# A change to a kernel

A Trainium2 kernel in raw Bass. Each change is traced through the code before it is run; then its result is given, and at the end why.

## The inputs

From the reference program:

~~~python
kernel_name = 'mk_gnn_ffn_d1_gnn_r8_b2bea6'
~~~

The reference program's inputs, by name, type and shape:

~~~text
x: float32 [1250, 512]
src: int32 [20000]
dst: int32 [20000]
edge_attr_64: float32 [20000, 64]
L0_gnn_W1: float32 [1088, 512]
L0_gnn_b1: float32 [512]
L0_gnn_W2: float32 [512, 512]
L0_gnn_b2: float32 [512]
L0_gnn_W3: float32 [1024, 512]
L0_gnn_b3: float32 [512]
L0_gnn_W4: float32 [512, 512]
L0_gnn_b4: float32 [512]
L0_gnn_gamma: float32 [512]
L0_gnn_beta: float32 [512]
L0_ffn_gate_weight: float32 [16, 512]
L0_ffn_w1: float32 [16, 256, 512]
L0_ffn_w2: float32 [16, 512, 256]
~~~

## The kernel

This version passes the check below. Parts that the changes do not touch are left out, as marked.

~~~python
from contextlib import ExitStack
import concourse.bass as bass
from concourse import mybir
F32 = mybir.dt.float32
F32R = mybir.dt.float32r
I32 = mybir.dt.int32
ALU = mybir.AluOpType
ACT = mybir.ActivationFunctionType
AX_X = mybir.AxisListType.X
NODES, HID, EDGES, EDIM = 1250, 512, 20000, 64
EXPERTS, FFN = 16, 256
P = 128
# ... lines 13 to 15 left out
KC = HID // P
EP = 125
EJ = EDGES // EP
TILES = 2 * ((EDGES + 2 * P - 1) // (2 * P))
ROWS = TILES * P
# ... lines 21 to 26 stand in the diff
X_MAX = 20.75
EXP_LN_SET = "natural_log_exp_and_others"
NO_NODE = 1 << 20
# ... lines 30 to 32 left out
assert EP == NB
assert TILES % 2 == 0 and PAIRS % 2 == 1
assert VISITS >= (EDGES + P - 1) // P + BLOCKS - 1 and RING >= BLOCKS - 1 + 4
# ... lines 36 to 46 left out
def f32(ap):
    return ap.bitcast(F32)
# ... lines 49 to 64 left out
def gnn_ffn_kernel(nc, x, src, dst, edge_attr, W1, b1, W2, b2, W3, b3, W4, b4, gamma, beta, gate_w, w1, w2, out):
    top = ExitStack()
    with top:
# ... lines 68 to 76 left out
        def sb(name, shape, dt, ctx=top):
            return ctx.enter_context(nc.sbuf_tensor(name, shape, dt))
        ident = sb("ident", [P, P], F32)
# ... lines 80 to 82 left out
        bias_at = nc.sbuf_base
# ... lines 84 to 89 left out
        node_ctx = ExitStack()
        xn_all = sb("xn_all", [NB, BLOCKS, HID], F32, node_ctx)
        w_raw = sb("w_raw", [P, 2 * KC, HID], F32, node_ctx)
# ... lines 93 to 101 stand in the diff
        block_i = sb("block_i", [P, VISITS], I32, edge_ctx)
# ... lines 103 to 108 stand in the diff
        node_phase(nc, locals())
        node_ctx.close()
        ffn_phase(nc, locals())
def prologue(nc, T):
    x, src, dst, edge_attr = T["x"], T["src"], T["dst"], T["edge_attr"]
    W1, W2 = T["W1"], T["W2"]
    ident, ones, minus_r, plus_r, bias_r = T["ident"], T["ones"], T["minus_r"], T["plus_r"], T["bias_r"]
    eps_col, half_col, agg, tri = T["eps_col"], T["half_col"], T["agg"], T["tri"]
    W2h, W2l, Wch, Wcl = T["W2h"], T["W2l"], T["Wch"], T["Wcl"]
    slot_i, block_i, dloc, iota_n = T["slot_i"], T["block_i"], T["dloc"], T["iota_n"]
    w1_raw, w1h, w1l = T["w_raw"], T["w1h"], T["w1l"]
    xn_all, src_table, dst_table = T["xn_all"], T["src_table"], T["dst_table"]
    ea_scr, idx_scr, dst_scr = T["ea_scr"], T["idx_scr"], T["dst_scr"]
    ctx, sems = ExitStack(), []
    with ctx:
        def sb(name, shape, dt):
            return ctx.enter_context(nc.sbuf_tensor(name, shape, dt))
# ... lines 126 to 188 left out
        S = {n: sem(n) for n in names}
# ... lines 190 to 231 left out
        def _(pool):
# ... lines 233 to 254 left out
            for k in range(KC + KC // 2, 2 * KC):
                pool.wait_ge(S["w1_hi"], k + 1)
                nc.gpsimd.tensor_tensor(w1l[:, k, :], w1_raw[:, k, :], f32(w1h[:, k, :]), ALU.subtract).then_inc(S["w1_dst_lo"], 1)
# ... lines 258 to 292 left out
            def step(i, c):
                t, k, _ = item(i, c)
                if within(t, BLOCKS) and not first_tiles(t):
                    pool.wait_ge(S["xn_ready"], t + 1)
                    need(pool, S["xt_tr"], t - 1)
                    nc.gpsimd.tensor_copy(xn_op[0:NB, k, :], xn_all[:, bass.ds(t, 1), :].rearrange("p a d -> p (a d)")).then_inc(S["op_ready"], 1)
# ... lines 299 to 318 left out
        def _(act):
# ... lines 320 to 332 left out
            def step(i, c):
                t, k, _ = item(i, c)
                if within(t, BLOCKS):
                    act.wait_ge(S["xt_tr"], t + 1)
                    need(act, S["b_ready"], t - 1)
                    nc.scalar.activation(xTh[:, k, :], ps_t[:, k, 0:KC * NE], ACT.Copy).then_inc(S["xT_hi"], 1)
                if isinstance(i, int) and c == 0:
                    act.wait_ge(S["bias_in"], 64)
                    nc.scalar.activation(bias_hi[:, 0, :], bias_raw[:, 0, :], ACT.Copy).then_inc(S["bias_hi_ready"], 1)
                    w1_hi(1)
                if isinstance(i, int) and c == 1:
                    nc.scalar.activation(bias_hi[:, 1:, :], bias_raw[:, 1:, :], ACT.Copy).then_inc(S["bias_hi_ready"], 1)
                t, k, used = item(i, c - 1)
                if within(t, BLOCKS):
                    act.wait_ge(S["a_ready"], t + 1)
                    need(act, a_stored[k], used * 32)
                    nc.scalar.activation(tabs[:, k, 0, :], ps_a[0:NB, k, :], ACT.Copy).then_inc(S["a_out"], 1)
                if isinstance(i, int) and c == 3:
                    act.wait_ge(S["w2_in"], 16)
                    nc.scalar.activation(W2h[:], w2_raw, ACT.Copy).then_inc(S["edge_hi"], 1)
                    act.wait_ge(S["wc_in"], 32)
                    nc.scalar.activation(Wch[:], wc_raw[:], ACT.Copy).then_inc(S["edge_hi"], 1)
            steps(act, step, 0, BLOCKS, 4, BLOCKS - 1)
        @block.vector
        def _(dve):
# ... lines 358 to 371 left out
            def normalised(first, end):
                for t in range(first, end):
                    nc.vector.tensor_scalar(xn_all[:, t, :], x_raw[0:NB, t, :], mv[:, t, 0:1], rs[:, 2, t:t + 1], ALU.subtract, ALU.mult).then_inc(S["xn_ready"], 1)
            normalised(0, 2)
            dve.wait_ge(S["const"], 1)
            for t in range(2):
                nc.vector.tensor_scalar(xn_op[0:NB, t, :], x_raw[0:NB, t, :], mv[:, t, 0:1], rs[:, 2, t:t + 1], ALU.subtract, ALU.mult).then_inc(S["op_ready"], 1)
            c.inc(nc.vector.tensor_copy(plus_r[:], ones[0:2, :]))
            c.inc(nc.vector.tensor_scalar(minus_r[:], ones[:], -1.0, None, ALU.mult))
            for k in range(KC):
                dve.wait_ge(S["w1_hi"], k + 1)
                nc.vector.tensor_tensor(w1l[:, k, :], w1_raw[:, k, :], f32(w1h[:, k, :]), ALU.subtract).then_inc(S["w1_lo"], 1)
# ... lines 384 to 443 left out
            def places():
                unsorted = dve.value_load(flag_i[0:1, 0:1], min_val=0, max_val=EDGES)
                with dve.If(unsorted > 0):
# ... lines 447 to 451 left out
                    nc.vector.tensor_tensor(rank[:, 0:BLOCKS, :], rank[:, 1:BLOCKS + 1, :], rank[:, 0:BLOCKS, :], ALU.subtract).then_inc(S["rank_step"], 1)
                    nc.vector.tensor_tensor(below[:, 0:BLOCKS, :], below[:, 1:BLOCKS + 1, :], below[:, 0:BLOCKS, :], ALU.subtract).then_inc(S["rank_step"], 1)
# ... lines 454 to 463 left out
            def step(i, c):
                t, k, _ = item(i, c)
                if within(t, BLOCKS):
                    dve.wait_ge(S["xT_hi"], t + 1)
                    nc.vector.tensor_tensor(xTl[:, k, :], ps_t[:, k, 0:KC * NE], f32(xTh[:, k, :]), ALU.subtract).then_inc(S["xT_lo"], 1)
                if isinstance(i, int) and c == 0:
                    bias_rows(0, 1, 1)
                    for w in range(KC, KC + KC // 2):
                        dve.wait_ge(S["w1_hi"], w + 1)
                        nc.vector.tensor_tensor(w1l[:, w, :], w1_raw[:, w, :], f32(w1h[:, w, :]), ALU.subtract).then_inc(S["w1_dst_lo"], 1)
# ... lines 474 to 497 left out
        def _(pe):
            pe.wait_ge(S["const"], 1)
            def step(i, c):
                t, k, _ = item(i, c)
                if within(t, BLOCKS):
                    pe.wait_ge(S["op_ready"], t + 1)
                    need(pe, S["xT_lo"], t - 1)
                    for q in range(KC):
                        ins = nc.tensor.transpose(ps_t[:, k, q * NE:(q + 1) * NE], xn_op[:, k, q * P:(q + 1) * P], ident[0:NE, 0:NE])
# ... lines 507 to 532 left out
            for n, rows in enumerate(VISIT_PARTS):
                ins = nc.tensor.transpose(ps_m[0:rows, 128 + n:129 + n], tile_f[0:1, n * P:n * P + rows], ident[0:1, 0:1])
# ... lines 535 to 537 left out
            for n, rows in enumerate(VISIT_PARTS):
                ins = nc.tensor.transpose(ps_m[:, 256 + n * P:256 + n * P + rows], vdst_f[0:rows, n, :], ident[0:rows, 0:rows])
# ... lines 540 to 542 left out
def edge_phase(nc, T):
    W2h, W2l, Wch, Wcl = T["W2h"], T["W2l"], T["Wch"], T["Wcl"]
    ident, minus_r, bias_r, half_col, iota_n = T["ident"], T["minus_r"], T["bias_r"], T["half_col"], T["iota_n"]
# ... lines 546 to 552 stand in the diff
            return ctx.enter_context(nc.sbuf_tensor(name, shape, dt))
        def sem(name):
            sems.append(nc.alloc_semaphore(name))
            return sems[-1]
        def over_w3h(name, shape, part):
            return nc.alloc_sbuf_tensor_at(name, shape, F32, offset=T["w3h_at"] + part * HID * 4)
# ... lines 559 to 565 stand in the diff
        def half_of(w, first):
            return w[:, first:first + KC, :].rearrange("p a n -> p (a n)").rearrange("p (s d e) -> p s d e", s=2, d=KC)
# ... lines 568 to 573 stand in the diff
            return [sem(f"{name}{k}") for k in range(n)]
# ... lines 575 to 581 stand in the diff
        FIRST, LAST = -5, SUMS + 4
        def exists(p):
            return 0 <= p < PAIRS
# ... lines 585 to 594 left out
        act_parts = {PAIRS: (0, 1, 2, 3), PAIRS + 1: (4, 5, 6, 7)}
        dve_parts = {PAIRS + 4: (0,), PAIRS + 5: (1,), PAIRS + 6: (2,), PAIRS + 7: (3,)}
        pool_parts = {PAIRS + 3: (4, 5, 6, 7)}
        hi_order = act_parts[PAIRS] + act_parts[PAIRS + 1]
        @block.sync
        def _(sp):
            for s in range(FIRST, LAST + 1):
                p = s + 5
                if exists(p):
                    k = p % IN
                    if p >= IN:
                        sp.wait_ge(*loaded(both_gath, GA, p - IN, 32))
                        sp.wait_ge(S["eaT_ps"], p - IN + 1)
                    edges = slice(p * E2, (p + 1) * E2)
                    sp.dma_start(idx_sl[:, k], idx_scr[edges, :].rearrange("(j p) r -> p j r", p=P)).then_inc(idx_in[k], 16)
                    for half in range(2):
                        sp.dma_start(ea_sl[:, k, :, half * EDIM:(half + 1) * EDIM], ea_scr[edges, :].rearrange("(j p) d -> p j d", p=P)).then_inc(ea_in[k], 16)
# ... lines 612 to 617 stand in the diff
                p = s + 2
                if exists(p):
                    k = p % GA
                    pool.wait_ge(*loaded(idx_in, IN, p, 16))
                    if p >= GA:
                        pool.wait_ge(S["gath_read"], p - GA + 1)
                    for j in range(2):
                        pool.indirect_dma_start(out=gath[:, k, j, :], out_offset=None, in_=src_table[:, :],
                                                in_offset=bass.IndirectOffsetOnAxis(ap=idx_sl[:, p % IN, j, 0:1], axis=0)).then_inc(src_gath[k], 16)
                p = s + 1
                if exists(p):
                    k = p % GA
                    pool.wait_ge(*loaded(src_gath, GA, p, 32))
                    for j in range(2):
                        pool.indirect_dma_start(out=gath[:, k, j, :], out_offset=None, in_=dst_table[:, :],
                                                in_offset=bass.IndirectOffsetOnAxis(ap=idx_sl[:, p % IN, j, 1:2], axis=0),
                                                compute_op=ALU.add).then_inc(both_gath[k], 16)
                p = s - 4
                if exists(p):
                    pool.wait_ge(S["msg_hi_ready"], p + 1)
                    need(pool, S["sum_ps"], ring_free(p))
                    nc.gpsimd.tensor_tensor(msg_lo[:, ring(p)][:, 1], act2[:, p % A2, 1], f32(msg_hi[:, ring(p)][:, 1]), ALU.subtract).then_inc(S["msg_lo1_ready"], 1)
                for w in pool_parts.get(s, ()):
# ... lines 641 to 646 stand in the diff
            for s in range(FIRST, LAST + 1):
                p, g, n = s, s - 2, s + 1
                a1, a2 = act1[:, p % 2], act2[:, g % A2]
# ... lines 650 to 654 left out
                if exists(g):
                    act.wait_ge(S["lin2_ps"], g + 1)
                    if g >= A2:
                        act.wait_ge(S["msg_lo0_ready"], g - A2 + 1)
                        act.wait_ge(S["msg_lo1_ready"], g - A2 + 1)
                    nc.scalar.activation(a2, ps_2[:, g % 2], ACT.Exp, scale=-1.0).then_inc(S["exp2"], 1)
# ... lines 661 to 665 left out
                if exists(n):
# ... lines 667 to 669 left out
                    nc.scalar.activation(eaT[:, n % 2, :], ps_1[:, n % 2, 0, :], ACT.Copy).then_inc(S["eaT_hi"], 1)
# ... lines 671 to 673 left out
                if exists(g):
                    act.wait_ge(S["inc2"], g + 1)
                    nc.scalar.activation(a2, a2, ACT.Square).then_inc(S["sq2"], 1)
                if exists(g):
                    act.wait_ge(S["sq2"], g + 1)
                    nc.scalar.activation(a2, a2, ACT.Ln, bias=half_col[:], scale=0.5).then_inc(S["ln2"], 1)
                if exists(g):
                    act.wait_ge(S["ln2"], g + 1)
                    nc.scalar.activation(a2, a2, ACT.Exp, scale=-1.0).then_inc(S["quot2"], 1)
                for w in act_parts.get(s, ()):
                    act.wait_ge(S["w3_in"], 16)
# ... lines 685 to 690 stand in the diff
                return dve.value_load(block_i[0:1, p * 2 + j:p * 2 + j + 1], min_val=0, max_val=BLOCKS - 1)
            def add_sums(p, j, b):
                row = agg[:, bass.ds(b, 1), :].rearrange("p a d -> p (a d)")
                dve.wait_ge(S["sum_ps"], p + 1)
                if p * 2 + j > 0:
                    dve.wait_ge(S["summed"], p * 2 + j)
                nc.vector.tensor_tensor(row, row, sums(p)[0:NB, j, :], ALU.add).then_inc(S["summed"], 1)
            for s in range(FIRST, LAST + 1):
                p, r, g, f, m, o = s, s - 1, s - 2, s - 3, s - 4, s - 5
                a1, h, a2, a3, a4 = act1[:, p % 2], act1[:, r % 2], act2[:, g % A2], act2[:, f % A2], act2[:, m % A2]
                if exists(p):
                    dve.wait_ge(S["eaT_hi"], p + 1)
                    nc.vector.tensor_tensor(eaT[EDIM:, p % 2, :], ps_1[EDIM:, p % 2, 0, :], f32(eaT[EDIM:, p % 2, :]), ALU.subtract).then_inc(S["eaT_lo"], 1)
                if visited(o):
                    add_sums(o, 1, second)
                if exists(r):
                    dve.wait_ge(S["quot1"], r + 1)
                    nc.vector.scalar_tensor_tensor(out=h, in0=h, scalar=1.0, in1=ps_1[:, r % 2],
                                                   op0=ALU.subtract, op1=ALU.mult).then_inc(S["h_ready"], 1)
                if visited(f):
                    if f >= OH:
                        dve.wait_ge(S["sum_ps"], f - OH + 1)
                    nc.vector.tensor_tensor(onehot[:, f % OH], iota_n[:].unsqueeze(1).to_broadcast([P, 2, NE]),
                                            dloc[:, 2 * f:2 * f + 2].unsqueeze(2).to_broadcast([P, 2, NE]), ALU.is_equal).then_inc(S["onehot_ready"], 1)
                if exists(m):
                    dve.wait_ge(S["msg_hi_ready"], m + 1)
                    need(dve, S["sum_ps"], ring_free(m))
                    nc.vector.tensor_tensor(msg_lo[:, ring(m)][:, 0], a4[:, 0], f32(msg_hi[:, ring(m)][:, 0]), ALU.subtract).then_inc(S["msg_lo0_ready"], 1)
                if exists(r):
                    dve.wait_ge(S["h_ready"], r + 1)
                    if r >= 2:
                        dve.wait_ge(S["lin2_ps"], r - 1)
                    nc.vector.tensor_copy(hTh[:, r % 2], h).then_inc(S["h_hi"], 1)
                if exists(f):
                    dve.wait_ge(S["quot2"], f + 1)
                    nc.vector.scalar_tensor_tensor(out=a3, in0=a3, scalar=1.0, in1=ps_2[:, f % 2],
                                                   op0=ALU.subtract, op1=ALU.mult).then_inc(S["msg_ready"], 1)
# ... lines 728 to 734 left out
                if exists(r):
                    dve.wait_ge(S["h_hi"], r + 1)
                    nc.vector.tensor_tensor(hTl[:, r % 2], h, f32(hTh[:, r % 2]), ALU.subtract).then_inc(S["h_lo"], 1)
                if visited(m):
                    second = visit_block(m, 1)
                if exists(g):
                    dve.wait_ge(S["exp2"], g + 1)
                    nc.vector.tensor_scalar(a2, a2, EXP_MAX, 1.0, ALU.min, ALU.add).then_inc(S["inc2"], 1)
                if exists(f):
                    need(dve, S["sum_ps"], ring_free(f))
                    dve.wait_ge(S["msg_ready"], f + 1)
                    nc.vector.tensor_copy(msg_hi[:, ring(f)], a3).then_inc(S["msg_hi_ready"], 1)
                for w in dve_parts.get(s, ()):
                    dve.wait_ge(S["lin2_ps"], PAIRS)
                    dve.wait_ge(S["w3_hi"], hi_order.index(w) + 1)
                    nc.vector.tensor_tensor(w3l[:, w, :], w_raw[:, w, :], f32(w3h[:, w, :]), ALU.subtract).then_inc(S["w3_lo"], 1)
        @block.tensor
        def _(pe):
# ... lines 753 to 769 left out
            for s in range(FIRST, LAST + 1):
# ... lines 771 to 775 left out
                if exists(p):
                    pe.wait_ge(*loaded(both_gath, GA, p, 32))
                    pe.wait_ge(S["eaT_lo"], p + 1)
                    gathered_bank(p, 0)
                    if p >= 5:
                        pe.wait_ge(S["summed"], (p - 4) * 2)
                    gathered_bank(p, 1).then_inc(S["gath_read"], 1)
# ... lines 783 to 790 left out
                if exists(g):
                    lo_tile(g, 1).then_inc(S["lin2_ps"], 1)
                if visited(m):
                    pe.wait_ge(S["onehot_ready"], m + 1)
                    pe.wait_ge(S["msg_lo0_ready"], min(m + 1, PAIRS))
                    pe.wait_ge(S["msg_lo1_ready"], min(m + 1, PAIRS))
                    pe.wait_ge(S["h_ready"], min(m + 4, PAIRS))
                    o = sums(m)
                    for j in range(2):
                        for lo, part in enumerate((msg_hi, msg_lo)):
                            ins = nc.tensor.matmul(o[0:NE, j, :], onehot[:, m % OH, j, :], part[:, bass.ds(slots[j], 1), :].rearrange("p a n -> p (a n)"),
                                                   start=lo == 0, stop=lo == 1)
                    ins.then_inc(S["sum_ps"], 1)
                if exists(r):
                    if r >= 2:
                        pe.wait_ge(S["msg_ready"], r - 1)
                    pe.wait_ge(S["h_hi"], r + 1)
                    hi_tile(r, 1)
                if exists(n):
                    pe.wait_ge(*loaded(ea_in, IN, n, 32))
                    if n >= 2:
                        pe.wait_ge(S["h_ready"], n - 1)
                    if n >= 5:
                        pe.wait_ge(S["summed"], (n - 5) * 2 + 1)
                    for j in range(2):
# ... lines 816 to 821 stand in the diff
    ident, minus_r, plus_r, bias_r = T["ident"], T["minus_r"], T["plus_r"], T["bias_r"]
    half_col, eps_col, agg, xn_all = T["half_col"], T["eps_col"], T["agg"], T["xn_all"]
    w_raw, w3h, w3l = T["w_raw"], T["w3h"], T["w3l"]
    x1_all, lg, xl_scr = T["x1_all"], T["lg"], T["xl_scr"]
    E = EXPERTS
    KK = 2 * KC
    ctx = ExitStack()
    with ctx:
        def sb(name, shape, dt=F32):
            return ctx.enter_context(nc.sbuf_tensor(name, shape, dt))
        def pb(name, shape):
# ... lines 833 to 842 stand in the diff
        catTl = sb("catTl", [P, 2, KK * NE], F32R)
        u = sb("u", [NE, 2, HID])
        uTh = sb("uTh", [P, 2, KC * NE], F32R)
        uTl = sb("uTl", [P, 2, KC * NE], F32R)
        y = sb("y", [NB, 2, HID])
        gate = sb("gate", [E, HID])
        gateT = sb("gateT", [P, KC, 2, E], F32R)
        xlTh = sb("xlTh", [P, KC * NE], F32R)
        xlTl = sb("xlTl", [P, KC * NE], F32R)
        xl_op = sb("xl_op", [NE, 2, HID])
# ... lines 853 to 864 stand in the diff
        xl_stored = [sem(f"xl_stored{k}") for k in range(2)]
        block = ctx.enter_context(nc.Block())
        def first_tile(t):
            return isinstance(t, int) and t == 0
        FIRST, LAST, LO, HI = -1, BLOCKS + 4, 5, BLOCKS - 2
# ... lines 870 to 878 stand in the diff
                z, kz, _ = item(i, c - 3)
                if within(z, BLOCKS):
# ... lines 881 to 892 left out
        def _(pool):
            nc.gpsimd.memset(cat_op[:, 1], 0.0).then_inc(S["zeroed"], 1)
            nc.gpsimd.memset(xl_op[:], 0.0).then_inc(S["zeroed"], 1)
            pool.wait_ge(S["zeroed"], 2)
            def step(i, c):
                t, k, _ = item(i, c + 1)
                if within(t, BLOCKS) and not first_tile(t):
                    need(pool, S["cat_ps"], t - 1)
                    nc.gpsimd.tensor_copy(cat_op[0:NB, k, 0:HID], xn_all[:, bass.ds(t, 1), :].rearrange("p a d -> p (a d)"))
# ... lines 902 to 908 stand in the diff
        @block.scalar
        def _(act):
# ... lines 911 to 918 stand in the diff
                act.wait_ge(S[ready], t * 2 + 1)
                nc.scalar.activation(rs[:, n, 1:2], rs[:, n, 0:1], ACT.Exp, scale=-0.5).then_inc(S[ready], 1)
            def step(i, c):
# ... lines 922 to 925 left out
                if within(v, BLOCKS):
                    act.wait_ge(S["uT_ps"], v + 1)
                    need(act, S["out_ps"], v - 1)
                    nc.scalar.activation(uTh[:, kv, :], ps_v[:, 0:KC * NE], ACT.Copy).then_inc(S["uT_hi"], 1)
                t, k, _ = item(i, c)
                n, kn, _ = item(i, c + 1)
                if within(n, BLOCKS):
                    act.wait_ge(S["cat_ps"], n + 1)
# ... lines 934 to 942 stand in the diff
                if within(t, BLOCKS):
                    act.wait_ge(S["exp"], t + 1)
                    nc.scalar.activation(u[0:NB, k, :], u[0:NB, k, :], ACT.Square, bias=1.0).then_inc(S["sq"], 1)
                z, _, _ = item(i, c - 4)
                if within(z, BLOCKS):
                    act.wait_ge(S["xlT_ps"], z + 1)
                    need(act, S["lg_ps"], z)
                    nc.scalar.activation(xlTh[:], ps_x[:, 0:KC * NE], ACT.Copy).then_inc(S["xlT_hi"], 1)
                if within(t, BLOCKS):
                    act.wait_ge(S["sq"], t + 1)
                    nc.scalar.activation(u[0:NB, k, :], u[0:NB, k, :], ACT.Ln, bias=half_col[0:NB, :], scale=0.5).then_inc(S["ln"], 1)
                    act.wait_ge(S["ln"], t + 1)
                    nc.scalar.activation(u[0:NB, k, :], u[0:NB, k, :], ACT.Exp, scale=-1.0).then_inc(S["quot"], 1)
                if within(p, BLOCKS):
                    act.wait_ge(S["x1_ready"], p + 1)
                    nc.scalar.activation(x1_all[:, bass.ds(p, 1), :].rearrange("p a d -> p (a d)"), y[:, kp, :], ACT.Copy).then_inc(S["x1_done"], 1)
                    rstd(1, p, "var_x", "rstd_x")
            steps(act, step, FIRST, LAST, LO, HI)
        @block.vector
        def _(dve):
# ... lines 963 to 972 stand in the diff
            def step(i, c):
                def link(name, m, ins):
# ... lines 975 to 984 left out
                def logits():
                    l, _, _ = item(i, c - 5)
                    if within(l, BLOCKS):
                        dve.wait_ge(S["lg_ps"], l + 1)
                        nc.vector.tensor_copy(lg[:, bass.ds(l, 1), :].rearrange("p a e -> p (a e)"), ps_x[0:NB, 0:2 * E]).then_inc(S["lg_out"], 1)
                def xl_lo():
                    w, _, _ = item(i, c - 4)
                    if within(w, BLOCKS):
                        dve.wait_ge(S["xlT_hi"], w + 1)
                        nc.vector.tensor_tensor(xlTl[:], ps_x[:, 0:KC * NE], f32(xlTh[:]), ALU.subtract).then_inc(S["xlT_lo"], 1)
                p, kp, _ = item(i, c - 2)
                yk = y[:, kp, :]
                if within(p, BLOCKS):
                    dve.wait_ge(S["out_ps"], p + 1)
                    nc.vector.tensor_tensor(yk, xn_all[:, bass.ds(p, 1), :].rearrange("p a d -> p (a d)"), ps_o[0:NB, kp, :], ALU.subtract).then_inc(S["y_ready"], 1)
# ... lines 1000 to 1008 left out
                if within(z, BLOCKS):
# ... lines 1010 to 1012 left out
                    nc.vector.tensor_scalar(xl_op[0:NB, kz, :], y[:, kz, :], mv[:, 1, 0:1], rs[:, 1, 2:3], ALU.subtract, ALU.mult).then_inc(S["xl_ready"], 1)
                if within(p, BLOCKS):
                    dve.wait_ge(S["var_y"], p + 1)
                    nc.vector.scalar_tensor_tensor(out=yk, in0=yk, scalar=mv[:, 0, 0:1], in1=gamma_b[0:NB, :], op0=ALU.subtract, op1=ALU.mult).then_inc(S["y_scaled"], 1)
                v, kv, _ = item(i, c - 1)
                if within(v, BLOCKS):
                    dve.wait_ge(S["uT_hi"], v + 1)
                    nc.vector.tensor_tensor(uTl[:, kv, :], ps_v[:, 0:KC * NE], f32(uTh[:, kv, :]), ALU.subtract).then_inc(S["uT_lo"], 1)
# ... lines 1021 to 1023 left out
                if within(n, BLOCKS):
                    dve.wait_ge(S["cat_hi"], n + 1)
                    nc.vector.tensor_tensor(catTl[:, kn, :].rearrange("p (a n) -> p a n", a=2), ps_c[:, :, 0:KC * NE],
# ... lines 1027 to 1035 stand in the diff
                    nc.vector.tensor_scalar(u[0:NB, k, :], ps_u[0:NB, k, :], X_MAX, None, ALU.min).then_inc(S["bounded"], 1)
                if not within(t, BLOCKS) and not tail:
                    xl_lo()
# ... lines 1039 to 1051 left out
                if within(t, BLOCKS):
                    dve.wait_ge(S["quot"], t + 1)
                    nc.vector.scalar_tensor_tensor(out=u[0:NB, k, :], in0=u[0:NB, k, :], scalar=1.0, in1=ps_u[0:NB, k, :],
                                                   op0=ALU.subtract, op1=ALU.mult).then_inc(S["u_ready"], 1)
# ... lines 1056 to 1066 stand in the diff
                def lin(first, end):
                    for q in range(first, end):
                        hi, lo = catTh[:, k, q * NE:(q + 1) * NE], catTl[:, k, q * NE:(q + 1) * NE]
# ... lines 1070 to 1073 left out
                if within(t, BLOCKS):
                    pe.wait_ge(S["cat_lo"], t + 1)
# ... lines 1076 to 1079 left out
                if within(v, BLOCKS):
                    pe.wait_ge(S["u_ready"], v + 1)
                    need(pe, S["uT_lo"], v)
                    for q in range(KC):
                        ins = nc.tensor.transpose(ps_v[:, q * NE:(q + 1) * NE], u[:, kv, q * P:(q + 1) * P], ident[0:NE, 0:NE])
                    ins.then_inc(S["uT_ps"], 1)
                n, kn, _ = item(i, c + 1)
                if within(n, BLOCKS):
                    if first_tile(n):
                        pe.wait_ge(S["first_op"], 2)
                    else:
                        pe.wait_ge(S["op_ready"], n)
                    need(pe, S["cat_lo"], n)
# ... lines 1093 to 1098 stand in the diff
                    for q in range(KC):
                        hi, lo = xlTh[:, q * NE:(q + 1) * NE], xlTl[:, q * NE:(q + 1) * NE]
                        nc.tensor.matmul(ps_x[0:NE, 0:2 * E], hi, gateT[:, q].rearrange("p n e -> p (n e)"), start=(q == 0), stop=False)
                        ins = nc.tensor.matmul(ps_x[0:NE, 0:E], lo, gateT[:, q, 0, :], start=False, stop=(q == KC - 1))
                    ins.then_inc(S["lg_ps"], 1)
                if within(t, BLOCKS):
                    lin(KC, KK).then_inc(S["lin_ps"], 1)
# ... lines 1106 to 1118 stand in the diff
                    for q in range(KC):
                        hi, lo = uTh[:, kv, q * NE:(q + 1) * NE], uTl[:, kv, q * NE:(q + 1) * NE]
                        nc.tensor.matmul(out2, hi, w4h[:, q, :], start=False, stop=False)
                        nc.tensor.matmul(out2, hi, w4l[:, q, :], start=False, stop=False)
                        ins = nc.tensor.matmul(out2, lo, w4h[:, q, :], start=False, stop=(q == KC - 1))
                    ins.then_inc(S["out_ps"], 1)
            steps(pe, step, FIRST, LAST, LO, HI)
def ffn_phase(nc, T):
    ident, ones, tri, lg = T["ident"], T["ones"], T["tri"], T["lg"]
    x1_all, xl_scr, route_scr, out = T["x1_all"], T["xl_scr"], T["route_scr"], T["out"]
    E, FC, RT = EXPERTS, FFN // P, ROUTE_TILES
    WS, XG = 4, 4
    GB = 512 // NB
    ctx = ExitStack()
    with ctx:
        def sb(name, shape, dt=F32):
            return ctx.enter_context(nc.sbuf_tensor(name, shape, dt))
        def pb(name, shape):
            return ctx.enter_context(nc.psum_tensor(name, shape, F32))
        def over_bias(name, shape, offset):
            return nc.alloc_sbuf_tensor_at(name, shape, F32, offset=T["bias_at"] + offset)
# ... lines 1140 to 1175 left out
        w_raw = sb("f_w_raw", [P, WS, FC * HID])
# ... lines 1177 to 1199 left out
        S = {n: sem(n) for n in names}
# ... lines 1201 to 1230 left out
        def _(pool):
# ... lines 1232 to 1253 left out
            for part in (gw3, y3):
                nc.gpsimd.tensor_scalar(part, ones[0:ROWS, 0:1].to_broadcast(list(part.shape)), 0.0, None, ALU.mult).then_inc(S["out_zeroed"], 1)
            pool.wait_ge(S["gw3_hi"], 2)
            nc.gpsimd.tensor_tensor(gw3[64:64 + E, 0:NODES], gwT[:], f32(gw3[0:E, 0:NODES]), ALU.subtract).then_inc(S["gw3_lo"], 1)
        @block.scalar
        def _(act):
            def hi_w1(i, c):
                e, e_slot, _ = item(i, c, WS)
                for f in range(FC):
                    act.wait_ge(S["w1T_ps"], e * FC + (f + 1))
                    nc.scalar.activation(w1Th[:, bass.ds(e, 1), :, f * P:(f + 1) * P].rearrange("p a q f -> p (a q) f"),
                                         bank(e_slot, f).rearrange("p (q f) -> p q f", q=KC), ACT.Copy).then_inc(S["w1T_hi"], 1)
# ... lines 1266 to 1271 left out
            for t in range(-1, RT):
                n = t + 1
                if n < RT:
                    act.wait_ge(S["xgT_ps"], n + 1)
                    need(act, S["h_ps"], n - 1)
                    nc.scalar.activation(xgTh[:, n % 2, :], ps_t[:, n % 2, :], ACT.Copy).then_inc(S["xgT_hi"], 1)
# ... lines 1278 to 1281 left out
            def transposed_weights():
                act.wait_ge(S["gw_ps"], 1)
                for n, ps in enumerate((ps_t[0:E, 0, :], ps_t[0:E, 1, :], ps_b[0:E, :])):
                    cols = slice(n * GB * NB, min((n + 1) * GB, BLOCKS) * NB)
                    nc.scalar.activation(gwT[:, cols], ps[:, 0:cols.stop - cols.start], ACT.Copy).then_inc(S["gw_out"], 1)
# ... lines 1287 to 1298 left out
            for r in (0, 32):
                nc.scalar.activation(gw3[r:r + E, 0:NODES], gwT[:], ACT.Copy).then_inc(S["gw3_hi"], 1)
            act.wait_ge(S["yT_ps"], 1)
            nc.scalar.activation(y3[0:E, :], ps_m[0:E, :], ACT.Copy).then_inc(S["y3_hi"], 1)
            act.wait_ge(S["y3_hi"], 1)
            nc.scalar.activation(y3[64:64 + E, :], f32(y3[0:E, :]), ACT.Copy).then_inc(S["y3_hi"], 1)
        @block.vector
        def _(dve):
# ... lines 1307 to 1321 left out
            nc.vector.tensor_tensor(wt[:, 0, :], best[:, 1, :], best[:, 0, :], ALU.subtract).then_inc(S["diff"], 1)
# ... lines 1323 to 1348 left out
            def lo_w1(i, c):
                e, e_slot, _ = item(i, c, WS)
                for f in range(FC):
                    dve.wait_ge(S["w1T_hi"], e * FC + (f + 1))
                    part = (slice(None), bass.ds(e, 1), slice(None), slice(f * P, (f + 1) * P))
# ... lines 1354 to 1379 left out
                    nc.vector.tensor_tensor(cols, cols, ps_s[:, m % 2, 0:FC], ALU.add).then_inc(S["summed"], 1)
# ... lines 1381 to 1498 left out
~~~

## The check

Each version is built for the chip and then run in the instruction-level simulator with its race detector on. The run must end, and the outputs must be finite and agree with the reference within bounds. A version can fail by a data race, a semaphore race, a deadlock, NaN or inf, wrong values, a read of memory that it has not written, or a refusal by the build. The simulator fills memory that was never written with NaN and refuses most reads of bytes that still belong to an earlier tile.

## Change 1, to the kernel above

~~~diff
--- before.py
+++ after.py
@@ -21,6 +21,7 @@
 VISITS = TILES + BLOCKS - 2
 VISITS += VISITS % 2
 RING = 14
+GATHERED = 3
 PAIRS = TILES // 2
 EPS = 1e-5
 EXP_MAX = float(2 ** 30)
@@ -93,9 +94,9 @@
         w3h_at = nc.sbuf_base
         w1h = w3h = sb("w1h_w3h", [P, 2 * KC, HID], F32R, node_ctx)
         w1l = w3l = sb("w1l_w3l", [P, 2 * KC, HID], F32R, node_ctx)
+        W2h = w4h = sb("W2h_w4h", [P, KC, HID], F32R, node_ctx)
+        W2l = w4l = sb("W2l_w4l", [P, KC, HID], F32R, node_ctx)
         edge_ctx = ExitStack()
-        W2h = sb("W2h", [P, KC, HID], F32R, edge_ctx)
-        W2l = sb("W2l", [P, KC, HID], F32R, edge_ctx)
         Wch = sb("Wch", [P, HID], F32R, edge_ctx)
         Wcl = sb("Wcl", [P, HID], F32R, edge_ctx)
         slot_i = sb("slot_i", [P, VISITS], I32, edge_ctx)
@@ -103,6 +104,10 @@
         dloc = sb("dloc", [P, VISITS], F32, edge_ctx)
         iota_n = sb("iota_n", [P, NE], F32, edge_ctx)
         prologue(nc, locals())
+        gath_at = (nc.sbuf_top - GATHERED * 2 * HID * 4) // 32 * 32
+        gath = nc.alloc_sbuf_tensor_at("gath", [P, GATHERED, 2, HID], F32, offset=gath_at)
+        staged = gath[:].rearrange("p g j n -> p (g j) n")
+        w4_raw, gamma_b, beta_b = staged[:, 0:KC, :], staged[:, KC, :], staged[:, KC + 1, :]
         edge_phase(nc, locals())
         edge_ctx.close()
         x1_all = agg
@@ -546,7 +551,7 @@
     slot_i, block_i, dloc, agg = T["slot_i"], T["block_i"], T["dloc"], T["agg"]
     w_raw, w3h, w3l = T["w_raw"], T["w3h"], T["w3l"]
     src_table, dst_table, ea_scr, idx_scr = T["src_table"], T["dst_table"], T["ea_scr"], T["idx_scr"]
-    IN, GA, A2, OH, E2 = 4, 3, 3, 3, 2 * P
+    IN, GA, A2, OH, E2 = 4, GATHERED, 3, 3, 2 * P
     ctx, sems = ExitStack(), []
     with ctx:
         def sb(name, shape, dt=F32):
@@ -559,7 +564,7 @@
         idx_sl = sb("idx_sl", [P, IN, 2, 2], I32)
         eaT = w3h[:, 0, :].rearrange("p (s e) -> p s e", s=2)
         ea_sl = over_w3h("ea_sl", [P, IN, 2, 2 * EDIM], 1)
-        gath = sb("gath", [P, GA, 2, HID])
+        gath, w4_raw, w4h, w4l = T["gath"], T["w4_raw"], W2h, W2l
         act2 = sb("act2", [P, A2, 2, HID])
         msg_hi = sb("msg_hi", [P, RING, HID], F32R)
         msg_lo = sb("msg_lo", [P, RING, HID], F32R)
@@ -568,6 +573,7 @@
         hTh, hTl = half_of(w3l, 0), half_of(w3l, KC)
         act1 = over_w3h("act1", [P, 2, KC, E2], KC)
         onehot = sb("onehot", [P, OH, 2, NE], F32R)
+        assert nc.sbuf_base <= T["gath_at"]
         ps_1 = ctx.enter_context(nc.psum_tensor("ps_1", [P, 2, KC, E2], F32))
         ps_2 = ctx.enter_context(nc.psum_tensor("ps_2", [P, 2, 2, HID], F32))
         def slots(name, n):
@@ -575,7 +581,7 @@
         idx_in, ea_in = slots("idx_in", IN), slots("ea_in", IN)
         src_gath, both_gath = slots("src_gath", GA), slots("both_gath", GA)
         names = ("eaT_ps eaT_hi eaT_lo gath_read lin1_ps exp1 inc1 sq1 ln1 quot1 h_ready h_hi h_lo lin2_ps "
-                 "exp2 inc2 sq2 ln2 quot2 msg_ready msg_hi_ready msg_lo0_ready msg_lo1_ready onehot_ready sum_ps summed w3_in w3_hi w3_lo").split()
+                 "exp2 inc2 sq2 ln2 quot2 msg_ready msg_hi_ready msg_lo0_ready msg_lo1_ready onehot_ready sum_ps summed w3_in w3_hi w3_lo w4_in w4_hi w4_lo gb_in").split()
         S = {n: sem("e_" + n) for n in names}
         block = ctx.enter_context(nc.Block())
         SUMS = VISITS // 2
@@ -612,6 +618,11 @@
                 if s == PAIRS - 3:
                     sp.wait_ge(*loaded(both_gath, GA, PAIRS - 1, 32))
                     sp.dma_start(w_raw[:], T["W3"].rearrange("(k p) n -> p k n", p=P)).then_inc(S["w3_in"], 16)
+            sp.wait_ge(S["gath_read"], PAIRS)
+            sp.dma_start(w4_raw, T["W4"].rearrange("(k p) n -> p k n", p=P)).then_inc(S["w4_in"], 16)
+            for part, row in ((T["gamma_b"], T["gamma"]), (T["beta_b"], T["beta"])):
+                sp.dma_start(part, row.rearrange("(a n) -> a n", a=1).to_broadcast([P, HID])).then_inc(S["gb_in"], 16)
+            sp.wait_ge(S["gb_in"], 32)
         @block.gpsimd
         def _(pool):
             for s in range(FIRST, LAST + 1):
@@ -641,6 +652,9 @@
                     pool.wait_ge(S["lin2_ps"], PAIRS)
                     pool.wait_ge(S["w3_hi"], hi_order.index(w) + 1)
                     nc.gpsimd.tensor_tensor(w3l[:, w, :], w_raw[:, w, :], f32(w3h[:, w, :]), ALU.subtract).then_inc(S["w3_lo"], 1)
+            for q in range(KC):
+                pool.wait_ge(S["w4_hi"], q + 1)
+                nc.gpsimd.tensor_tensor(w4l[:, q, :], w4_raw[:, q, :], f32(w4h[:, q, :]), ALU.subtract).then_inc(S["w4_lo"], 1)
         @block.scalar
         def _(act):
             nc.scalar.preload_act_table_set(EXP_LN_SET)
@@ -685,6 +699,10 @@
                     if w >= KC:
                         act.wait_ge(S["h_lo"], PAIRS)
                     nc.scalar.activation(w3h[:, w, :], w_raw[:, w, :], ACT.Copy).then_inc(S["w3_hi"], 1)
+            act.wait_ge(S["w4_in"], 16)
+            act.wait_ge(S["lin2_ps"], PAIRS)
+            for q in range(KC):
+                nc.scalar.activation(w4h[:, q, :], w4_raw[:, q, :], ACT.Copy).then_inc(S["w4_hi"], 1)
         @block.vector
         def _(dve):
             def visit_block(p, j):
@@ -816,6 +834,7 @@
                         ins = nc.tensor.transpose(ps_1[:, n % 2, 0, j * P:(j + 1) * P], ea_sl[:, n % IN, j, :], ident[:])
                     ins.then_inc(S["eaT_ps"], 1)
             pe.wait_ge(S["w3_lo"], 2 * KC)
+            pe.wait_ge(S["w4_lo"], KC)
     nc.clear_and_free_semaphores(sems)
     nc.all_engine_barrier()
 def node_phase(nc, T):
@@ -833,10 +852,8 @@
             return ctx.enter_context(nc.psum_tensor(name, shape, F32))
         def sem(name):
             return ctx.enter_context(nc.semaphore("n_" + name))
-        w4h = sb("w4h", [P, KC, HID], F32R)
-        w4l = sb("w4l", [P, KC, HID], F32R)
-        gamma_b = sb("gamma_b", [P, HID])
-        beta_b = sb("beta_b", [P, HID])
+        w4h, w4l = T["w4h"], T["w4l"]
+        gamma_b, beta_b = T["gamma_b"], T["beta_b"]
         x_sl = sb("x_sl", [NB, 2, HID])
         cat_op = sb("cat_op", [NE, 2, 2 * HID])
         catTh = sb("catTh", [P, 2, KK * NE], F32R)
@@ -853,12 +870,13 @@
         stats = sb("n_stats", [NB, 2, 6])
         mv = sb("n_mv", [NB, 2, 2])
         rs = sb("n_rs", [NB, 2, 5])
+        assert nc.sbuf_base <= T["gath_at"]
         ps_c = pb("ps_c", [P, 2, 512])
         ps_u = pb("ps_u", [P, 2, 512])
         ps_v = pb("ps_v", [P, 512])
         ps_o = pb("ps_o", [P, 2, 512])
         ps_x = pb("ps_x", [P, 512])
-        names = ("cat_zeroed u_zeroed first_op w4_in w4_hi w4_lo gb_in zeroed op_ready cat_ps cat_hi cat_lo lin_ps bounded exp sq ln quot "
+        names = ("cat_zeroed u_zeroed first_op zeroed op_ready cat_ps cat_hi cat_lo lin_ps bounded exp sq ln quot "
                  "u_ready uT_ps uT_hi uT_lo out_ps y_ready xb_ready x1_ready y_stats y_scaled x1_stats post_y post_x var_y rstd_y var_x rstd_x xl_ready x1_done xlT_ps xlT_hi xlT_lo gate_in gateT_ps gate_hi gate_lo lg_ps lg_out").split()
         S = {n: sem(n) for n in names}
         x_in = [sem(f"x_in{k}") for k in range(2)]
@@ -870,9 +888,6 @@
         @block.sync
         def _(sp):
             sp.dma_start(gate[:], T["gate_w"]).then_inc(S["gate_in"], 16)
-            sp.dma_start(w_raw[:, 0:KC, :], T["W4"].rearrange("(k p) n -> p k n", p=P)).then_inc(S["w4_in"], 16)
-            sp.dma_start(gamma_b[:], T["gamma"].rearrange("(a n) -> a n", a=1).to_broadcast([P, HID])).then_inc(S["gb_in"], 16)
-            sp.dma_start(beta_b[:], T["beta"].rearrange("(a n) -> a n", a=1).to_broadcast([P, HID])).then_inc(S["gb_in"], 16)
             x_rows = T["x"].rearrange("(i p) d -> i p d", p=NB)
             xl_rows = xl_scr.rearrange("(i p) d -> i p d", p=NB)
             def step(i, c):
@@ -902,7 +917,6 @@
                     nc.gpsimd.tensor_copy(cat_op[0:NB, k, HID:2 * HID], agg[:, bass.ds(t, 1), :].rearrange("p a d -> p (a d)")).then_inc(S["op_ready"], 1)
                 p, kp, used = item(i, c - 1)
                 if within(p, BLOCKS):
-                    pool.wait_ge(S["gb_in"], 32)
                     pool.wait_ge(x_in[kp], used * 32 + 32)
                     nc.gpsimd.tensor_tensor(x_sl[:, kp, :], x_sl[:, kp, :], beta_b[0:NB, :], ALU.add).then_inc(S["xb_ready"], 1)
             steps(pool, step, FIRST, LAST, LO, HI)
@@ -911,8 +925,6 @@
             nc.scalar.preload_act_table_set(EXP_LN_SET)
             act.wait_ge(S["cat_zeroed"], 1)
             nc.scalar.activation(cat_op[0:NB, 0, 0:HID], xn_all[:, 0, :], ACT.Copy).then_inc(S["first_op"], 1)
-            act.wait_ge(S["gateT_ps"], 1)
-            nc.scalar.activation(gateT[:, :, 0, :], ps_x[:, 0:KC * E].rearrange("p (q e) -> p q e", e=E), ACT.Copy).then_inc(S["gate_hi"], 1)
             def rstd(n, t, var, ready):
                 act.wait_ge(S[var], t + 1)
                 nc.scalar.activation(rs[:, n, 0:1], mv[:, n, 1:2], ACT.Ln, bias=eps_col[0:NB, :]).then_inc(S[ready], 1)
@@ -934,9 +946,8 @@
                     need(act, S["lin_ps"], n - 1)
                     nc.scalar.activation(catTh[:, kn, :].rearrange("p (a n) -> p a n", a=2), ps_c[:, :, 0:KC * NE], ACT.Copy).then_inc(S["cat_hi"], 1)
                 if first_tile(n):
-                    act.wait_ge(S["w4_in"], 16)
-                    for q in range(KC):
-                        nc.scalar.activation(w4h[:, q, :], w_raw[:, q, :], ACT.Copy).then_inc(S["w4_hi"], 1)
+                    act.wait_ge(S["gateT_ps"], 1)
+                    nc.scalar.activation(gateT[:, :, 0, :], ps_x[:, 0:KC * E].rearrange("p (q e) -> p q e", e=E), ACT.Copy).then_inc(S["gate_hi"], 1)
                 if within(t, BLOCKS):
                     act.wait_ge(S["bounded"], t + 1)
                     nc.scalar.activation(u[0:NB, k, :], u[0:NB, k, :], ACT.Exp).then_inc(S["exp"], 1)
@@ -963,10 +974,7 @@
             nc.vector.memset(cat_op[:, 0], 0.0).then_inc(S["cat_zeroed"], 1)
             dve.wait_ge(S["cat_zeroed"], 1)
             nc.vector.tensor_copy(cat_op[0:NB, 0, HID:2 * HID], agg[:, 0, :]).then_inc(S["first_op"], 1)
-            dve.wait_ge(S["gate_hi"], 1)
-            nc.vector.tensor_tensor(gateT[:, :, 1, :], ps_x[:, 0:KC * E].rearrange("p (q e) -> p q e", e=E), f32(gateT[:, :, 0, :]), ALU.subtract).then_inc(S["gate_lo"], 1)
             nc.vector.memset(u[:], 0.0).then_inc(S["u_zeroed"], 1)
-            dve.wait_ge(S["gb_in"], 32)
             dve.wait_ge(S["zeroed"], 2)
             dve.wait_ge(S["u_zeroed"], 1)
             NEWTON = 4
@@ -1027,9 +1035,8 @@
                                             f32(catTh[:, kn, :]).rearrange("p (a n) -> p a n", a=2), ALU.subtract).then_inc(S["cat_lo"], 1)
                 t, k, _ = item(i, c)
                 if first_tile(n):
-                    for q in range(KC):
-                        dve.wait_ge(S["w4_hi"], q + 1)
-                        nc.vector.tensor_tensor(w4l[:, q, :], w_raw[:, q, :], f32(w4h[:, q, :]), ALU.subtract).then_inc(S["w4_lo"], 1)
+                    dve.wait_ge(S["gate_hi"], 1)
+                    nc.vector.tensor_tensor(gateT[:, :, 1, :], ps_x[:, 0:KC * E].rearrange("p (q e) -> p q e", e=E), f32(gateT[:, :, 0, :]), ALU.subtract).then_inc(S["gate_lo"], 1)
                 if within(t, BLOCKS):
                     dve.wait_ge(S["lin_ps"], t + 1)
                     need(dve, S["uT_ps"], t - 1)
@@ -1056,11 +1063,11 @@
             steps(dve, step, FIRST, LAST, LO, HI)
         @block.tensor
         def _(pe):
-            pe.wait_ge(S["gate_in"], 16)
-            for q in range(KC):
-                ins = nc.tensor.transpose(ps_x[:, q * E:(q + 1) * E], gate[:, q * P:(q + 1) * P], ident[0:E, 0:E])
-            ins.then_inc(S["gateT_ps"], 1)
-            pe.wait_ge(S["gate_lo"], 1)
+            def gate_transposes():
+                pe.wait_ge(S["gate_in"], 16)
+                for q in range(KC):
+                    ins = nc.tensor.transpose(ps_x[:, q * E:(q + 1) * E], gate[:, q * P:(q + 1) * P], ident[0:E, 0:E])
+                ins.then_inc(S["gateT_ps"], 1)
             def step(i, c):
                 t, k, _ = item(i, c)
                 o = ps_u[0:NE, k, :]
@@ -1093,6 +1100,8 @@
                     for q in range(KK):
                         ins = nc.tensor.transpose(ps_c[:, q // KC, (q % KC) * NE:(q % KC + 1) * NE], cat_op[:, kn, q * P:(q + 1) * P], ident[0:NE, 0:NE])
                     ins.then_inc(S["cat_ps"], 1)
+                if first_tile(n):
+                    gate_transposes()
                 l, _, _ = item(i, c - 5)
                 if within(l, BLOCKS):
                     pe.wait_ge(S["xlT_lo"], l + 1)
@@ -1106,13 +1115,13 @@
                 z, kz, _ = item(i, c - 4)
                 if within(z, BLOCKS):
                     pe.wait_ge(S["xl_ready"], z + 1)
+                    pe.wait_ge(S["gate_lo"], 1)
                     need(pe, S["lg_out"], z)
                     for q in range(KC):
                         ins = nc.tensor.transpose(ps_x[:, q * NE:(q + 1) * NE], xl_op[:, kz, q * P:(q + 1) * P], ident[0:NE, 0:NE])
                     ins.then_inc(S["xlT_ps"], 1)
                 if within(v, BLOCKS):
                     pe.wait_ge(S["uT_lo"], v + 1)
-                    pe.wait_ge(S["w4_lo"], KC)
                     need(pe, S["y_ready"], v - 1)
                     out2 = ps_o[0:NE, kv, :]
                     nc.tensor.matmul(out2, minus_r[0:2, 0:NE], bias_r[0:2, 3, :], start=True, stop=False)
~~~

### Trace

1. The hunks, in order.
- `GATHERED = 3`, the gather ring depth.
- `W2h`/`W2l` move to `node_ctx` and gain the names `w4h`/`w4l`.
- `gath` is placed at `gath_at` under `sbuf_top`. Its six rows of `HID` are viewed as `w4_raw` (rows 0 to 3), `gamma_b` (row 4) and `beta_b` (row 5).
- Edge phase: `GA = GATHERED`, `gath` taken from `T`, a space assert, semaphores `w4_in w4_hi w4_lo gb_in`.
- Edge sp: DMAs of W4, gamma, beta into `gath`, then a wait on `gb_in` 32.
- Edge pool writes `w4l`, edge act writes `w4h`, edge pe waits `w4_lo` 4.
- Node phase: four tensors and four semaphores go, a second assert is added, and the W4, gamma and beta loads and their waits go.
- The `gateT` copy (act), subtract (dve) and `gate_transposes` (pe) move under `first_tile(n)`. The `gate_lo` wait moves before the `xl_op` transposes into `ps_x`.

2. Sizes. `gath` is 3·2·512·4 = 12288 bytes per partition, and `gath_at` is rounded down to 32. `KC` = 4, so rows 4 and 5 are slot 2 of the ring. In the edge phase the same 12 KiB only moved to the top. In the node phase `w4h`, `w4l` (8 KiB each) and gamma, beta (2 KiB each) leave, 20 KiB. The two W2 tensors (16 KiB) stay and 12 KiB at the top is reserved, a net growth of 8 KiB. The total cannot be formed from the printed lines, so the second assert is left open.

3. Can the new DMAs overwrite gathered rows still in use? `TILES` = 2·79 = 158, `PAIRS` = 79. The last pairs 76, 77, 78 use slots 1, 2, 0. sp waits `S["gath_read"]` ≥ 79, raised by `gathered_bank(p, 1).then_inc(S["gath_read"], 1)`. The Trainium skill, "TensorE: Matmul & The Clock Gate", states that matmuls start and end in program order, so 79 covers every PE read of `gath`. Each read followed `pe.wait_ge(*loaded(both_gath, GA, p, 32))`, and those DMAs followed the `src_gath` wait, so every indirect write had landed too. The body of `gathered_bank` is left out. The three new DMAs hit disjoint rows.

4. Does W4 clash with W3? `w4_raw` lies in `gath` and W3 lies in `w_raw`, so they share no bytes.

5. Can act overwrite `W2h` while PE still reads it? act waits `w4_in` 16 and `act.wait_ge(S["lin2_ps"], PAIRS)`. `lin2_ps` is raised by `lo_tile(g, 1)`, once per pair. In the pe loop `hi_tile(r, 1)` for a pair is issued in an earlier step than its `lo_tile(g, 1)`, so 79 stands behind the last second-layer matmul. The tile bodies are left out. The output is F32R from ScalarE, the same form as the `w3h` copy directly before it, which writes another tensor.

6. Pool's `w4l` write. `pool.wait_ge(S["w4_hi"], q + 1)` for q = 0..3 meets values 1..4, all from act in order. It orders the read of `w4h[:, q]` and, through act's waits, the read of `w4_raw` and the overwrite of `W2l`. Pool also waited `lin2_ps` 79 itself in `pool_parts` at s = 82. All operands are SBUF, which GpSimd may use. It follows the `w3l` subtracts, which touch other bytes.

7. Is there a cycle at the tail of the edge phase? sp needs PE only. act needs sp and PE's loop. Pool needs act. PE waits `w4_lo` 4 after its loop. All new waits sit after the engines' loops, so nothing inside a loop depends on them.

8. Are the new semaphores ordered with `nc.clear_and_free_semaphores(sems)`? `w4_in` 16 is waited by act, `w4_hi` 4 by pool, `w4_lo` 4 by pe and `gb_in` 32 by sp. Each is waited at its full count. `gb_in` is shared by two DMAs in flight, and the Trainium skill, "DMA: Bandwidth & Descriptors", warns that a partial count proves nothing. The only wait is at 32, the sum of both.

9. The removed node waits: `gb_in` on pool and dve, `w4_in` on act, `w4_hi` on dve, `w4_lo` on pe. All their producers now complete before the engines of step 8 reach `nc.all_engine_barrier()`. `gamma_b[0:NB, :]` and `beta_b[0:NB, :]` slice partitions 0 to 124 of views that the DMAs wrote through those same views on all 128 partitions. `w4h` and `w4l` live in `node_ctx`, which survives `edge_ctx.close()`. The values are the same hi/lo split as before.

10. Do node tensors land on gamma and beta? `assert nc.sbuf_base <= T["gath_at"]` follows the last `sb` call, so an overlap would be a build refusal and not a corruption. Prologue tensors that held those top bytes are finished before the edge phase writes `gath`; the end of the prologue is left out.

11. The gate chain at step i + c = −1, where n = 0. With `LO` = 5 this step lies outside the rolled range, so `first_tile(n)` sees the int 0 once, as it did for the W4 code that stood there. PE transposes `cat_op` and raises `cat_ps` 1, waits `gate_in` 16, writes `ps_x`, and raises `gateT_ps` 1. act copies `catTh` (`cat_hi` 1), waits `gateT_ps` 1, and raises `gate_hi` 1. dve does `cat_lo` 1, waits `gate_hi` 1, and raises `gate_lo` 1. PE's next step waits `cat_lo` 1, which dve raises before its gate wait. `first_op` 2 and `u_zeroed` are raised before the loop with no gate wait in front. No cycle forms.

12. PSUM bank of `ps_x`, the sharpest spot. The Trainium skill, "PSUM — Partial Sum Buffer", says two engines in one bank and quadrant collide, reads included. PE write, act read and dve read are chained by `gateT_ps` and `gate_hi`. The next PE write is the `xl_op` transpose for z = 0 at step 4, behind `pe.wait_ge(S["gate_lo"], 1)`. The logits matmul for l = 0 comes at step 5, later on PE, so its write of `ps_x` and its read of both halves of `gateT` are behind the same wait. act's `xlTh` copy waits `xlT_ps`, and dve's reads wait `xlT_hi` and `lg_ps`. Repeating the wait at value 1 for z = 1..9 is harmless, since `gate_lo` has one increment.

13. Weighing. No printed line gives a certain fault. What stays open is the node-phase assert after 8 KiB of growth and the simulator's view of `gath`, placed by offset and read across the barrier under its own name. The riskiest new accesses are the DMA into `gath`, closed by `sp.wait_ge(S["gath_read"], PAIRS)`, and act's overwrite of `W2h`, closed by `act.wait_ge(S["lin2_ps"], PAIRS)`. The version is expected to pass.

Verdict before the run: it passes the check (chance of passing: 80 in 100).

### Result

The version passed the check. It also gave the right result on a Trainium2 chip.

## Why change 1 passed

A near version read memory that it had not written, or went out of bounds:

~~~text
RuntimeError: Attempt to read data for sbuf tensor beta_b_17085 (id: 84) accessed memory that's potentially conflicting with
  - gath_995 (line 564, 
~~~

From that version to this one:

~~~diff
--- before.py
+++ after.py
@@ -106,4 +106,7 @@
         prologue(nc, locals())
         gath_at = (nc.sbuf_top - GATHERED * 2 * HID * 4) // 32 * 32
+        gath = nc.alloc_sbuf_tensor_at("gath", [P, GATHERED, 2, HID], F32, offset=gath_at)
+        staged = gath[:].rearrange("p g j n -> p (g j) n")
+        w4_raw, gamma_b, beta_b = staged[:, 0:KC, :], staged[:, KC, :], staged[:, KC + 1, :]
         edge_phase(nc, locals())
         edge_ctx.close()
@@ -562,8 +565,5 @@
         eaT = w3h[:, 0, :].rearrange("p (s e) -> p s e", s=2)
         ea_sl = over_w3h("ea_sl", [P, IN, 2, 2 * EDIM], 1)
-        gath = nc.alloc_sbuf_tensor_at("gath", [P, GA, 2, HID], F32, offset=T["gath_at"])
-        staged = gath[:].rearrange("p g j n -> p (g j) n")
-        w4_raw, gb = staged[:, 0:KC, :], staged[:, KC:KC + 2, :]
-        w4h, w4l = W2h, W2l
+        gath, w4_raw, w4h, w4l = T["gath"], T["w4_raw"], W2h, W2l
         act2 = sb("act2", [P, A2, 2, HID])
         msg_hi = sb("msg_hi", [P, RING, HID], F32R)
@@ -621,6 +621,6 @@
             sp.wait_ge(S["gath_read"], PAIRS)
             sp.dma_start(w4_raw, T["W4"].rearrange("(k p) n -> p k n", p=P)).then_inc(S["w4_in"], 16)
-            for n, row in enumerate((T["gamma"], T["beta"])):
-                sp.dma_start(gb[:, n, :], row.rearrange("(a n) -> a n", a=1).to_broadcast([P, HID])).then_inc(S["gb_in"], 16)
+            for part, row in ((T["gamma_b"], T["gamma"]), (T["beta_b"], T["beta"])):
+                sp.dma_start(part, row.rearrange("(a n) -> a n", a=1).to_broadcast([P, HID])).then_inc(S["gb_in"], 16)
             sp.wait_ge(S["gb_in"], 32)
         @block.gpsimd
@@ -854,5 +854,5 @@
             return ctx.enter_context(nc.semaphore("n_" + name))
         w4h, w4l = T["w4h"], T["w4l"]
-        gamma_b, beta_b = (nc.alloc_sbuf_tensor_at(n, [P, HID], F32, offset=T["gath_at"] + (KC + k) * HID * 4) for k, n in enumerate(("gamma_b", "beta_b")))
+        gamma_b, beta_b = T["gamma_b"], T["beta_b"]
         x_sl = sb("x_sl", [NB, 2, HID])
         cat_op = sb("cat_op", [NE, 2, 2 * HID])
~~~

The weakest place was gamma and beta, which are written in the edge phase and read in the node phase at bytes placed by offset. The deciding rule comes from the check and the message: the simulator refuses most reads of bytes that still belong to an earlier tile.

The near version wrote both rows through `gb[:, n, :]`, a view of `gath`. Its node phase then made new tensors, `nc.alloc_sbuf_tensor_at(n, [P, HID], F32, offset=T["gath_at"] + (KC + k) * HID * 4)`, and read them with no write under those names. For k = 1 that is row 5, 5·512·4 = 10240 bytes past `gath_at`. The message names this pair: `beta_b_17085` against `gath_995`. The reader is likely pool's `tensor_tensor(x_sl[:, kp, :], x_sl[:, kp, :], beta_b[0:NB, :], ALU.add)`.

This version allocates `gath` once, outside both phases, and sets `gamma_b`, `beta_b` to `staged[:, KC, :]`, `staged[:, KC + 1, :]`. The DMAs write `T["gamma_b"]` and `T["beta_b"]`, and the node phase reads the same views, so writer and reader name one tensor. `sp.wait_ge(S["gb_in"], 32)` and `nc.all_engine_barrier()` order them.

The addresses and printed waits are the same in both versions, so the near version would likely read correct bytes on a chip (not run).

The trace in hindsight. Step 9 decided it: the node phase reads gamma and beta through the views that the DMAs wrote, all under `gath`. The counts hold: 12288 bytes, `PAIRS` 79, slots 1, 2, 0, 8 KiB of node growth.

Steps 3 and 5 rested on the left-out bodies of `gathered_bank`, `lo_tile` and `hi_tile`. Step 10 rested on the left-out end of the prologue. Step 11 rested on the unprinted `steps` and `item`.

The pass settles both doubts of step 13: the node-phase assert held, and the simulator accepted `gath` read across the barrier. The near run shows that the second doubt was the real one.

To carry over. When a load moves into an earlier phase and its data waits in bytes placed by offset, check that the later reader uses a view of the tensor the DMA wrote. A second `alloc_sbuf_tensor_at` over the same bytes has no write under its own name, and the simulator refused its read.
